# A change to a kernel

A Trainium2 kernel in Tile for eight cores. Each change is traced through the code before it is run; then its result is given, and at the end why.

## The inputs

From the reference program:

~~~python
kernel_name = 'mk_xattn_seq_d1_seqx_r2_9a43aa'
~~~

The reference program's inputs, by name, type and shape, before any split over the cores:

~~~text
x: bfloat16 [8, 512, 1024]
ctx_2048: bfloat16 [8, 512, 1024]
mask_Bx1xSxS2_ff0: bfloat16 [8, 1, 512, 512]
L0_xattn_Wq: bfloat16 [1024, 1024]
L0_xattn_bq: bfloat16 [1024]
L0_xattn_Wk: bfloat16 [1024, 256]
L0_xattn_bk: bfloat16 [256]
L0_xattn_Wv: bfloat16 [1024, 256]
L0_xattn_bv: bfloat16 [256]
L0_xattn_Wo: bfloat16 [1024, 1024]
L0_xattn_bo: bfloat16 [1024]
L0_xattn_gamma: bfloat16 [1024]
L0_xattn_beta: bfloat16 [1024]
~~~

## The kernel

This version passes the check below.

~~~python
import concourse.bass as bass
import concourse.tile as tile
from concourse import mybir
F32 = mybir.dt.float32
BF16 = mybir.dt.bfloat16
ACT = mybir.ActivationFunctionType
ALU = mybir.AluOpType
AX = mybir.AxisListType
CORES = ("core_a", "core_b", "hbm")
def input_shard_spec():
    return {
        "x": (CORES, None, None),
        "ctx_2048": (CORES, None, None),
        "mask_Bx1xSxS2_ff0": (CORES, None, None, None),
    }
def kernel(tc, ins, outs):
    nc = tc.nc
    out = outs[0]
    x = ins["x"]
    ctx = ins["ctx_2048"]
    mask = ins["mask_Bx1xSxS2_ff0"]
    Wq, bq = ins["L0_xattn_Wq"], ins["L0_xattn_bq"]
    Wk, bk = ins["L0_xattn_Wk"], ins["L0_xattn_bk"]
    Wv, bv = ins["L0_xattn_Wv"], ins["L0_xattn_bv"]
    Wo, bo = ins["L0_xattn_Wo"], ins["L0_xattn_bo"]
    gamma, beta = ins["L0_xattn_gamma"], ins["L0_xattn_beta"]
    SCALE = 1.0 / (32.0 ** 0.5)
    EPS = 1e-6
    from contextlib import ExitStack
    es = ExitStack()
    with es:
        P1 = es.enter_context(tc.sbuf_pool(name="persist", bufs=1))
        WK = es.enter_context(tc.sbuf_pool(name="work", bufs=2))
        PS_S = es.enter_context(tc.psum_pool(name="ps_s", bufs=2))
        PS_M = es.enter_context(tc.psum_pool(name="ps_m", bufs=2))
        xT = P1.tile([128, 8, 512], BF16, name="xT")
        cT = P1.tile([128, 8, 512], BF16, name="cT")
        wq = P1.tile([128, 8, 1024], BF16, name="wq")
        wqr = P1.tile([128, 8, 1024], BF16, name="wqr")
        wk = P1.tile([128, 8, 256], BF16, name="wk")
        wv = P1.tile([128, 8, 256], BF16, name="wv")
        wo = P1.tile([128, 8, 1024], BF16, name="wo")
        qT = P1.tile([128, 8, 512], BF16, name="qT")
        kT = P1.tile([128, 2, 512], BF16, name="kT")
        v1 = P1.tile([128, 4, 8, 33], BF16, name="v1")
        em = P1.tile([128, 4, 512], BF16, name="em")
        mk = P1.tile([128, 4, 512], BF16, name="mk")
        xr = P1.tile([128, 4, 1024], BF16, name="xr")
        brow = P1.tile([10, 128], BF16, name="brow")
        bqk = P1.tile([128, 10], F32, name="bqk")
        bqt, bkt = bqk[:, 0:8], bqk[:, 8:10]
        bvb = P1.tile([128, 256], BF16, name="bvb")
        bob = P1.tile([128, 1024], BF16, name="bob")
        gab = P1.tile([128, 1024], BF16, name="gab")
        beb = P1.tile([128, 1024], BF16, name="beb")
        ident = P1.tile([128, 128], BF16, name="ident")
        recip = P1.tile([128, 4, 32], F32, name="recip")
        nhalf = P1.tile([128, 1], F32, name="nhalf")
        from concourse.masks import make_identity
        make_identity(nc, ident[:])
        nc.vector.memset(nhalf[:], -0.5)
        nc.vector.memset(v1[:, :, :, 32:33], 1.0)
        nc.sync.dma_start_transpose(out=cT[:], in_=ctx[0])
        nc.scalar.dma_start(out=wk[:], in_=Wk.rearrange("(b p) n -> p b n", p=128))
        nc.sync.dma_start_transpose(out=xT[:], in_=x[0])
        nc.scalar.dma_start(out=wqr[:, :, 0:512], in_=Wq[:, 0:512].rearrange("(b p) n -> p b n", p=128))
        for a in range(2):
            nc.gpsimd.dma_start(
                out=brow[a * 4:a * 4 + 4, :].rearrange("j (g d) -> j g d", g=4),
                in_=bq[a * 512:(a + 1) * 512].rearrange("(g j d) -> j g d", g=4, j=4))
        nc.gpsimd.dma_start(out=brow[8:10, :], in_=bk.rearrange("(a r) -> a r", a=2))
        nc.scalar.dma_start(out=mk[:], in_=mask[0, 0].rearrange("(c p) s -> p c s", p=128))
        nc.scalar.dma_start(out=wv[:], in_=Wv.rearrange("(b p) n -> p b n", p=128))
        nc.scalar.dma_start(out=bvb[:], in_=bv[:].partition_broadcast(128))
        nc.scalar.dma_start(out=wqr[:, :, 512:1024], in_=Wq[:, 512:1024].rearrange("(b p) n -> p b n", p=128))
        nc.sync.dma_start(out=xr[:], in_=x[0].rearrange("(c p) n -> p c n", p=128))
        nc.sync.dma_start(out=bob[:], in_=bo[:].partition_broadcast(128))
        nc.sync.dma_start(out=wo[:], in_=Wo.rearrange("(b p) n -> p b n", p=128))
        nc.sync.dma_start(out=gab[:], in_=gamma[:].partition_broadcast(128))
        nc.sync.dma_start(out=beb[:], in_=beta[:].partition_broadcast(128))
        rmax = P1.tile([128, 4], F32, name="rmax")
        nmax = P1.tile([128, 4], F32, name="nmax")
        emn = P1.tile([128, 4, 512], BF16, name="emn")
        nc.vector.tensor_reduce(out=rmax[:], in_=mk[:], op=ALU.max, axis=AX.X)
        nc.vector.tensor_scalar(out=nmax[:], in0=rmax[:], scalar1=-1.0, scalar2=None, op0=ALU.mult)
        for lc in range(4):
            nc.scalar.activation(emn[:, lc, :], mk[:, lc, :], ACT.Exp, bias=nmax[:, lc:lc + 1], scale=1.0)
        def misc(dt=F32, n=512):
            return PS_M.tile([128, n], dt, name="misc", tag="misc")
        pb = misc(BF16, 1024)
        nc.tensor.transpose(pb[:, 0:10], brow[:], ident[0:10, 0:10])
        nc.vector.tensor_copy(out=bqk[:], in_=pb[:, 0:10])
        for hf in range(2):
            pt = misc(BF16, 1024)
            for c2 in range(2):
                for lc in range(4):
                    c = hf * 2 + c2
                    nc.tensor.transpose(pt[:, (c2 * 4 + lc) * 128:(c2 * 4 + lc + 1) * 128],
                                        emn[:, lc, c * 128:(c + 1) * 128], ident[:])
            nc.vector.tensor_copy(out=em[:, hf * 2:hf * 2 + 2, :].rearrange("p c l -> p (c l)"), in_=pt[:])
        def proj_k(a):
            ps = misc()
            for b in range(8):
                nc.tensor.matmul(ps[:], wk[:, b, a * 128:(a + 1) * 128], cT[:, b, :], start=b == 0, stop=b == 7)
            nc.vector.tensor_scalar(out=kT[:, a, :], in0=ps[:], scalar1=bkt[:, a:a + 1], scalar2=None, op0=ALU.add)
        def proj_q(a, j):
            ps = misc()
            for b in range(8):
                w = wq[:, b, a * 512 + j * 128:a * 512 + (j + 1) * 128]
                nc.tensor.matmul(ps[:], w, xT[:, b, :], start=b == 0, stop=b == 7)
            nc.vector.tensor_scalar(out=qT[:, a * 4 + j, :], in0=ps[:], scalar1=bqt[:, a * 4 + j:a * 4 + j + 1],
                                    scalar2=None, op0=ALU.add)
        def proj_v(c):
            ps = misc()
            for b in range(8):
                nc.tensor.matmul(ps[:, 0:256], cT[:, b, c * 128:(c + 1) * 128], wv[:, b, :], start=b == 0, stop=b == 7)
            nc.vector.tensor_tensor(out=v1[:, c, :, 0:32], in0=ps[:, 0:256].rearrange("p (g d) -> p g d", d=32),
                                    in1=bvb[:].rearrange("p (g d) -> p g d", d=32), op=ALU.add)
        def perm_q(a, eng):
            for b2 in range(2):
                B = slice(b2 * 4, b2 * 4 + 4)
                src = wqr[:, B, a * 512:(a + 1) * 512].rearrange("p b (g j d) -> p b g j d", g=4, j=4)
                dst = wq[:, B, a * 512:(a + 1) * 512].rearrange("p b (j g d) -> p b g j d", g=4, j=4)
                for j in range(4):
                    eng.tensor_copy(out=dst[:, :, :, j, :], in_=src[:, :, :, j, :])
        perm_q(0, nc.vector)
        perm_q(1, nc.vector)
        proj_k(0)
        for j in range(4):
            proj_q(0, j)
        for c in range(4):
            proj_v(c)
        proj_k(1)
        for j in range(4):
            proj_q(1, j)
        GROUPS = [(0, 3), (3, 6), (6, 9), (9, 12), (12, 14), (14, 16)]
        def attn_unit(lc, a, o):
            L = slice(lc * 128, (lc + 1) * 128)
            pt = WK.tile([128, 16, 512], BF16, name="pt", tag="pt")
            for (t0, t1) in GROUPS:
                sp = PS_S.tile([128, 3, 512], F32, name="sp", tag="sp")
                for t in range(t0, t1):
                    c, g = divmod(t, 4)
                    r = slice(32 * g, 32 * g + 32)
                    nc.tensor.matmul(sp[:, t - t0, :], kT[r, a, c * 128:(c + 1) * 128],
                                     qT[r, a * 4:a * 4 + 4, L], start=True, stop=True)
                nc.scalar.activation(pt[:, t0:t1, :], sp[:, 0:t1 - t0, :], ACT.Exp, scale=SCALE)
            for c in range(4):
                v = pt[:, c * 4:c * 4 + 4, :].rearrange("p g (j l) -> p (g j) l", j=4)
                e = em[:, c, L].unsqueeze(1).to_broadcast([128, 16, 128])
                eng = nc.gpsimd if c == 3 else nc.vector
                eng.tensor_tensor(out=v, in0=v, in1=e, op=ALU.mult)
            for gp in range(2):
                ps = misc()
                for hh in range(8):
                    g, j = gp * 2 + hh // 4, hh % 4
                    for c in range(4):
                        nc.tensor.matmul(ps[:, hh * 33:hh * 33 + 33],
                                         pt[:, c * 4 + g, j * 128:(j + 1) * 128], v1[:, c, a * 4 + g, :],
                                         start=c == 0, stop=c == 3)
                h0 = a * 16 + gp * 8
                pv = ps[:, 0:264].rearrange("p (h e) -> p h e", e=33)
                nc.vector.reciprocal(recip[:, lc, h0:h0 + 8], pv[:, :, 32])
                nc.vector.tensor_tensor(out=o[:, h0 * 32:(h0 + 8) * 32].rearrange("p (h d) -> p h d", d=32),
                                        in0=pv[:, :, 0:32],
                                        in1=recip[:, lc, h0:h0 + 8].unsqueeze(2).to_broadcast([128, 8, 32]),
                                        op=ALU.mult)
        def out_chunk(lc, o):
            tp = misc(BF16, 1024)
            for b in range(8):
                nc.tensor.transpose(tp[:, b * 128:(b + 1) * 128], o[:, b * 128:(b + 1) * 128], ident[:])
            oT = WK.tile([128, 8, 128], BF16, name="oT", tag="oT")
            nc.vector.tensor_copy(out=oT[:].rearrange("p b l -> p (b l)"), in_=tp[:])
            y = WK.tile([128, 1024], F32, name="y", tag="y")
            xb = WK.tile([128, 1024], F32, name="xb", tag="xb")
            nc.gpsimd.tensor_tensor(out=xb[:], in0=xr[:, lc, :], in1=bob[:], op=ALU.add)
            st = WK.tile([128, 2, 6], F32, name="st", tag="st")
            for n in range(2):
                N = slice(n * 512, (n + 1) * 512)
                ps = misc()
                for b in range(8):
                    nc.tensor.matmul(ps[:], oT[:, b, :], wo[:, b, N], start=b == 0, stop=b == 7)
                nc.vector.tensor_tensor(out=y[:, N], in0=ps[:], in1=xb[:, N], op=ALU.add)
                nc.vector.bn_stats(out=st[:, n, :], in_=y[:, N])
            mv = WK.tile([128, 2], F32, name="mv", tag="mv")
            nc.vector.bn_aggr(out=mv[:], in_=st[:].rearrange("p a b -> p (a b)"))
            ve = WK.tile([128, 1], F32, name="ve", tag="ve")
            nc.vector.tensor_scalar(out=ve[:], in0=mv[:, 1:2], scalar1=EPS, scalar2=None, op0=ALU.add)
            rs = WK.tile([128, 1], F32, name="rs", tag="rs")
            nc.gpsimd.tensor_tensor(out=rs[:], in0=ve[:], in1=nhalf[:], op=ALU.pow)
            yo = WK.tile([128, 1024], BF16, name="yo", tag="yo")
            z = yo
            nc.vector.tensor_scalar(out=z[:], in0=y[:], scalar1=mv[:, 0:1], scalar2=rs[:],
                                    op0=ALU.subtract, op1=ALU.mult)
            nc.vector.tensor_tensor(out=z[:], in0=z[:], in1=gab[:], op=ALU.mult)
            nc.vector.tensor_tensor(out=yo[:], in0=z[:], in1=beb[:], op=ALU.add)
            return yo
        for lc in range(4):
            o = WK.tile([128, 1024], BF16, name="o", tag="o")
            for a in range(2):
                attn_unit(lc, a, o)
            yo = out_chunk(lc, o)
            every = WK.tile([128, 8, 1024], BF16, name="every", tag="every")
            with tc.collective(replica_groups=[list(range(8))], shared_outs=[every[:]], sems=1) as cc:
                (recv,) = cc.sems
                inc = cc.remote_dma_broadcast_einops(every[:], yo[:], remote_sem=recv,
                                                     repeat="R p f -> S p R f")
                cc.wait_inc(recv, inc, acquire=[every[:]])
            nc.sync.dma_start(out=out[:, lc * 128:(lc + 1) * 128, :].rearrange("r p f -> p r f"),
                              in_=every[:])
~~~

## The check

Each version is built for the chip and then run in the instruction-level simulator with its race detector on. The run must end, and the outputs must be finite and agree with the reference within bounds. A version can fail by a data race, a semaphore race, a deadlock, NaN or inf, wrong values, a read of memory that it has not written, or a refusal by the build. The simulator fills memory that was never written with NaN and refuses most reads of bytes that still belong to an earlier tile. Tile gives a tile its slot at its first write; tiles of one tag take their slots in the order in which the code first writes them, while other ready work may be reordered; a deadlock over slots is found when the kernel is built. The race detector takes semaphore waits and drains, with what follows from them, as order. Queue order serves between TensorE's matmuls and transposes, except in the row-tile case below; on another engine it does not order a compute instruction's write after an earlier compute instruction's read, whatever the distance. It also counts as data races, when nothing orders them, two engines on one PSUM bank and 32-partition quadrant, reads included; two matmuls from different row tiles of one tiling mode into one bank and quadrant; and two Pool instructions in which different Q7 cores both read or both write the same 16 partitions, the cores being counted from each operand's start partition. A wait on an engine's compute instruction covers its earlier compute instructions. Most reads of SBUF or PSUM bytes last written under another tensor's name are refused, padding included.

## Change 1, to the kernel above

~~~diff
--- before.py
+++ after.py
@@ -1,11 +1,19 @@
 import concourse.bass as bass
 import concourse.tile as tile
 from concourse import mybir
+from concourse.libnrt import (
+    PhysicalAddress,
+    get_dma_mask_from_physical,
+    logical_to_physical_core_id,
+)
+from concourse.masks import make_identity
+from contextlib import ExitStack
 F32 = mybir.dt.float32
 BF16 = mybir.dt.bfloat16
 ACT = mybir.ActivationFunctionType
 ALU = mybir.AluOpType
 AX = mybir.AxisListType
+ENG = mybir.EngineType
 CORES = ("core_a", "core_b", "hbm")
 def input_shard_spec():
     return {
@@ -26,17 +34,16 @@
     gamma, beta = ins["L0_xattn_gamma"], ins["L0_xattn_beta"]
     SCALE = 1.0 / (32.0 ** 0.5)
     EPS = 1e-6
-    from contextlib import ExitStack
     es = ExitStack()
     with es:
         P1 = es.enter_context(tc.sbuf_pool(name="persist", bufs=1))
         WK = es.enter_context(tc.sbuf_pool(name="work", bufs=2))
-        PS_S = es.enter_context(tc.psum_pool(name="ps_s", bufs=2))
-        PS_M = es.enter_context(tc.psum_pool(name="ps_m", bufs=2))
+        PT = es.enter_context(tc.sbuf_pool(name="ptp", bufs=10))
+        PS_S = es.enter_context(tc.psum_pool(name="ps_s", bufs=5))
+        PS_M = es.enter_context(tc.psum_pool(name="ps_m", bufs=3))
         xT = P1.tile([128, 8, 512], BF16, name="xT")
         cT = P1.tile([128, 8, 512], BF16, name="cT")
         wq = P1.tile([128, 8, 1024], BF16, name="wq")
-        wqr = P1.tile([128, 8, 1024], BF16, name="wqr")
         wk = P1.tile([128, 8, 256], BF16, name="wk")
         wv = P1.tile([128, 8, 256], BF16, name="wv")
         wo = P1.tile([128, 8, 1024], BF16, name="wo")
@@ -44,7 +51,6 @@
         kT = P1.tile([128, 2, 512], BF16, name="kT")
         v1 = P1.tile([128, 4, 8, 33], BF16, name="v1")
         em = P1.tile([128, 4, 512], BF16, name="em")
-        mk = P1.tile([128, 4, 512], BF16, name="mk")
         xr = P1.tile([128, 4, 1024], BF16, name="xr")
         brow = P1.tile([10, 128], BF16, name="brow")
         bqk = P1.tile([128, 10], F32, name="bqk")
@@ -56,41 +62,51 @@
         ident = P1.tile([128, 128], BF16, name="ident")
         recip = P1.tile([128, 4, 32], F32, name="recip")
         nhalf = P1.tile([128, 1], F32, name="nhalf")
-        from concourse.masks import make_identity
+        rmax = P1.tile([128, 4], F32, name="rmax")
+        nmax = P1.tile([128, 4], F32, name="nmax")
+        arena = P1.tile([128, 28, 1024], BF16, name="arena")
+        wqr = arena[:, 0:8, :]
+        mk = arena[:, 8:10, :].rearrange("p a n -> p (a n)").rearrange("p (c s) -> p c s", c=4)
+        emn = arena[:, 10:12, :].rearrange("p a n -> p (a n)").rearrange("p (c s) -> p c s", c=4)
         make_identity(nc, ident[:])
         nc.vector.memset(nhalf[:], -0.5)
         nc.vector.memset(v1[:, :, :, 32:33], 1.0)
-        nc.sync.dma_start_transpose(out=cT[:], in_=ctx[0])
-        nc.scalar.dma_start(out=wk[:], in_=Wk.rearrange("(b p) n -> p b n", p=128))
-        nc.sync.dma_start_transpose(out=xT[:], in_=x[0])
-        nc.scalar.dma_start(out=wqr[:, :, 0:512], in_=Wq[:, 0:512].rearrange("(b p) n -> p b n", p=128))
+        def wview(W, c0, c1, b0=0, b1=8):
+            return W[b0 * 128:b1 * 128, c0:c1].rearrange("(b p) n -> p b n", p=128)
         for a in range(2):
             nc.gpsimd.dma_start(
                 out=brow[a * 4:a * 4 + 4, :].rearrange("j (g d) -> j g d", g=4),
                 in_=bq[a * 512:(a + 1) * 512].rearrange("(g j d) -> j g d", g=4, j=4))
         nc.gpsimd.dma_start(out=brow[8:10, :], in_=bk.rearrange("(a r) -> a r", a=2))
-        nc.scalar.dma_start(out=mk[:], in_=mask[0, 0].rearrange("(c p) s -> p c s", p=128))
-        nc.scalar.dma_start(out=wv[:], in_=Wv.rearrange("(b p) n -> p b n", p=128))
+        nc.sync.dma_start_transpose(out=cT[:, :, 0:256], in_=ctx[0, 0:256])
+        nc.scalar.dma_start(out=wk[:, :, 0:128], in_=wview(Wk, 0, 128))
+        nc.scalar.dma_start(out=wqr[:, 0:4, 0:512], in_=wview(Wq, 0, 512, 0, 4))
+        nc.scalar.dma_start(out=wqr[:, 4:8, 0:512], in_=wview(Wq, 0, 512, 4, 8))
+        nc.sync.dma_start_transpose(out=xT[:, :, 0:256], in_=x[0, 0:256])
+        nc.scalar.dma_start(out=mk, in_=mask[0, 0].rearrange("(c p) s -> p c s", p=128))
+        nc.sync.dma_start_transpose(out=cT[:, :, 256:512], in_=ctx[0, 256:512])
+        nc.scalar.dma_start(out=wv[:], in_=wview(Wv, 0, 256))
         nc.scalar.dma_start(out=bvb[:], in_=bv[:].partition_broadcast(128))
-        nc.scalar.dma_start(out=wqr[:, :, 512:1024], in_=Wq[:, 512:1024].rearrange("(b p) n -> p b n", p=128))
+        nc.scalar.dma_start(out=wk[:, :, 128:256], in_=wview(Wk, 128, 256))
+        nc.sync.dma_start(out=wqr[:, :, 512:1024], in_=wview(Wq, 512, 1024))
+        nc.sync.dma_start_transpose(out=xT[:, :, 256:512], in_=x[0, 256:512])
         nc.sync.dma_start(out=xr[:], in_=x[0].rearrange("(c p) n -> p c n", p=128))
         nc.sync.dma_start(out=bob[:], in_=bo[:].partition_broadcast(128))
-        nc.sync.dma_start(out=wo[:], in_=Wo.rearrange("(b p) n -> p b n", p=128))
+        nc.sync.dma_start(out=wo[:], in_=wview(Wo, 0, 1024))
         nc.sync.dma_start(out=gab[:], in_=gamma[:].partition_broadcast(128))
         nc.sync.dma_start(out=beb[:], in_=beta[:].partition_broadcast(128))
-        rmax = P1.tile([128, 4], F32, name="rmax")
-        nmax = P1.tile([128, 4], F32, name="nmax")
-        emn = P1.tile([128, 4, 512], BF16, name="emn")
-        nc.vector.tensor_reduce(out=rmax[:], in_=mk[:], op=ALU.max, axis=AX.X)
-        nc.vector.tensor_scalar(out=nmax[:], in0=rmax[:], scalar1=-1.0, scalar2=None, op0=ALU.mult)
-        for lc in range(4):
-            nc.scalar.activation(emn[:, lc, :], mk[:, lc, :], ACT.Exp, bias=nmax[:, lc:lc + 1], scale=1.0)
         def misc(dt=F32, n=512):
             return PS_M.tile([128, n], dt, name="misc", tag="misc")
-        pb = misc(BF16, 1024)
-        nc.tensor.transpose(pb[:, 0:10], brow[:], ident[0:10, 0:10])
-        nc.vector.tensor_copy(out=bqk[:], in_=pb[:, 0:10])
-        for hf in range(2):
+        def bias_prep():
+            pb = misc(BF16, 1024)
+            nc.tensor.transpose(pb[:, 0:10], brow[:], ident[0:10, 0:10])
+            nc.vector.tensor_copy(out=bqk[:], in_=pb[:, 0:10])
+        def mask_exp():
+            nc.vector.tensor_reduce(out=rmax[:], in_=mk, op=ALU.max, axis=AX.X)
+            nc.vector.tensor_scalar(out=nmax[:], in0=rmax[:], scalar1=-1.0, scalar2=None, op0=ALU.mult)
+            for lc in range(4):
+                nc.scalar.activation(emn[:, lc, :], mk[:, lc, :], ACT.Exp, bias=nmax[:, lc:lc + 1], scale=1.0)
+        def mask_t(hf):
             pt = misc(BF16, 1024)
             for c2 in range(2):
                 for lc in range(4):
@@ -98,90 +114,103 @@
                     nc.tensor.transpose(pt[:, (c2 * 4 + lc) * 128:(c2 * 4 + lc + 1) * 128],
                                         emn[:, lc, c * 128:(c + 1) * 128], ident[:])
             nc.vector.tensor_copy(out=em[:, hf * 2:hf * 2 + 2, :].rearrange("p c l -> p (c l)"), in_=pt[:])
-        def proj_k(a):
+        def perm_q(a, b2, eng):
+            B = slice(b2 * 4, b2 * 4 + 4)
+            src = wqr[:, B, a * 512:(a + 1) * 512].rearrange("p b (g j d) -> p b g j d", g=4, j=4)
+            dst = wq[:, B, a * 512:(a + 1) * 512].rearrange("p b (j g d) -> p b g j d", g=4, j=4)
+            for j in range(4):
+                eng.tensor_copy(out=dst[:, :, :, j, :], in_=src[:, :, :, j, :])
+        def evict_bias(dst, src, b, eng):
+            if eng == "act":
+                nc.scalar.activation(dst, src, ACT.Identity, bias=b, scale=1.0)
+            else:
+                nc.vector.tensor_scalar(out=dst, in0=src, scalar1=b, scalar2=None, op0=ALU.add)
+        def proj_k(a, h, eng="dve"):
+            H = slice(h * 256, h * 256 + 256)
             ps = misc()
             for b in range(8):
-                nc.tensor.matmul(ps[:], wk[:, b, a * 128:(a + 1) * 128], cT[:, b, :], start=b == 0, stop=b == 7)
-            nc.vector.tensor_scalar(out=kT[:, a, :], in0=ps[:], scalar1=bkt[:, a:a + 1], scalar2=None, op0=ALU.add)
-        def proj_q(a, j):
+                nc.tensor.matmul(ps[:, 0:256], wk[:, b, a * 128:(a + 1) * 128], cT[:, b, H], start=b == 0, stop=b == 7)
+            evict_bias(kT[:, a, H], ps[:, 0:256], bkt[:, a:a + 1], eng)
+        def proj_q(a, j, h, eng="dve"):
+            H = slice(h * 256, h * 256 + 256)
             ps = misc()
             for b in range(8):
-                w = wq[:, b, a * 512 + j * 128:a * 512 + (j + 1) * 128]
-                nc.tensor.matmul(ps[:], w, xT[:, b, :], start=b == 0, stop=b == 7)
-            nc.vector.tensor_scalar(out=qT[:, a * 4 + j, :], in0=ps[:], scalar1=bqt[:, a * 4 + j:a * 4 + j + 1],
-                                    scalar2=None, op0=ALU.add)
+                nc.tensor.matmul(ps[:, 0:256], wq[:, b, a * 512 + j * 128:a * 512 + (j + 1) * 128], xT[:, b, H],
+                                 start=b == 0, stop=b == 7)
+            evict_bias(qT[:, a * 4 + j, H], ps[:, 0:256], bqt[:, a * 4 + j:a * 4 + j + 1], eng)
         def proj_v(c):
             ps = misc()
             for b in range(8):
                 nc.tensor.matmul(ps[:, 0:256], cT[:, b, c * 128:(c + 1) * 128], wv[:, b, :], start=b == 0, stop=b == 7)
             nc.vector.tensor_tensor(out=v1[:, c, :, 0:32], in0=ps[:, 0:256].rearrange("p (g d) -> p g d", d=32),
                                     in1=bvb[:].rearrange("p (g d) -> p g d", d=32), op=ALU.add)
-        def perm_q(a, eng):
-            for b2 in range(2):
-                B = slice(b2 * 4, b2 * 4 + 4)
-                src = wqr[:, B, a * 512:(a + 1) * 512].rearrange("p b (g j d) -> p b g j d", g=4, j=4)
-                dst = wq[:, B, a * 512:(a + 1) * 512].rearrange("p b (j g d) -> p b g j d", g=4, j=4)
-                for j in range(4):
-                    eng.tensor_copy(out=dst[:, :, :, j, :], in_=src[:, :, :, j, :])
-        perm_q(0, nc.vector)
-        perm_q(1, nc.vector)
-        proj_k(0)
-        for j in range(4):
-            proj_q(0, j)
-        for c in range(4):
-            proj_v(c)
-        proj_k(1)
-        for j in range(4):
-            proj_q(1, j)
-        GROUPS = [(0, 3), (3, 6), (6, 9), (9, 12), (12, 14), (14, 16)]
-        def attn_unit(lc, a, o):
+        pts = {}
+        def burst(lc, a, c):
             L = slice(lc * 128, (lc + 1) * 128)
-            pt = WK.tile([128, 16, 512], BF16, name="pt", tag="pt")
-            for (t0, t1) in GROUPS:
-                sp = PS_S.tile([128, 3, 512], F32, name="sp", tag="sp")
-                for t in range(t0, t1):
-                    c, g = divmod(t, 4)
-                    r = slice(32 * g, 32 * g + 32)
-                    nc.tensor.matmul(sp[:, t - t0, :], kT[r, a, c * 128:(c + 1) * 128],
-                                     qT[r, a * 4:a * 4 + 4, L], start=True, stop=True)
-                nc.scalar.activation(pt[:, t0:t1, :], sp[:, 0:t1 - t0, :], ACT.Exp, scale=SCALE)
-            for c in range(4):
-                v = pt[:, c * 4:c * 4 + 4, :].rearrange("p g (j l) -> p (g j) l", j=4)
-                e = em[:, c, L].unsqueeze(1).to_broadcast([128, 16, 128])
-                eng = nc.gpsimd if c == 3 else nc.vector
-                eng.tensor_tensor(out=v, in0=v, in1=e, op=ALU.mult)
-            for gp in range(2):
-                ps = misc()
-                for hh in range(8):
-                    g, j = gp * 2 + hh // 4, hh % 4
-                    for c in range(4):
-                        nc.tensor.matmul(ps[:, hh * 33:hh * 33 + 33],
-                                         pt[:, c * 4 + g, j * 128:(j + 1) * 128], v1[:, c, a * 4 + g, :],
-                                         start=c == 0, stop=c == 3)
-                h0 = a * 16 + gp * 8
-                pv = ps[:, 0:264].rearrange("p (h e) -> p h e", e=33)
-                nc.vector.reciprocal(recip[:, lc, h0:h0 + 8], pv[:, :, 32])
-                nc.vector.tensor_tensor(out=o[:, h0 * 32:(h0 + 8) * 32].rearrange("p (h d) -> p h d", d=32),
-                                        in0=pv[:, :, 0:32],
-                                        in1=recip[:, lc, h0:h0 + 8].unsqueeze(2).to_broadcast([128, 8, 32]),
-                                        op=ALU.mult)
-        def out_chunk(lc, o):
+            pt = PT.tile([128, 4, 512], BF16, name="pt", tag="pt")
+            pts[lc, a, c] = pt
+            sps = []
+            for g in range(4):
+                sp = PS_S.tile([128, 512], F32, name="sp", tag="sp")
+                r = slice(32 * g, 32 * g + 32)
+                nc.tensor.matmul(sp[:], kT[r, a, c * 128:(c + 1) * 128],
+                                 qT[r, a * 4:a * 4 + 4, L], start=True, stop=True)
+                sps.append(sp)
+            for g in range(4):
+                nc.scalar.activation(pt[:, g, :], sps[g][:], ACT.Exp, scale=SCALE)
+            v = pt[:].rearrange("p g (j l) -> p (g j) l", j=4)
+            e = em[:, c, L].unsqueeze(1).to_broadcast([128, 16, 128])
+            eng = nc.gpsimd if c == 0 else nc.vector
+            eng.tensor_tensor(out=v, in0=v, in1=e, op=ALU.mult)
+        os_ = {}
+        def pv(lc, a, gp):
+            if a == 0 and gp == 0:
+                os_[lc] = WK.tile([128, 1024], BF16, name="o", tag="o")
+            o = os_[lc]
+            ps = misc()
+            for hh in range(8):
+                g, j = gp * 2 + hh // 4, hh % 4
+                for c in range(4):
+                    nc.tensor.matmul(ps[:, hh * 33:hh * 33 + 33],
+                                     pts[lc, a, c][:, g, j * 128:(j + 1) * 128], v1[:, c, a * 4 + g, :],
+                                     start=c == 0, stop=c == 3)
+            h0 = a * 16 + gp * 8
+            pvv = ps[:, 0:264].rearrange("p (h e) -> p h e", e=33)
+            nc.vector.reciprocal(recip[:, lc, h0:h0 + 8], pvv[:, :, 32])
+            nc.vector.tensor_tensor(out=o[:, h0 * 32:(h0 + 8) * 32].rearrange("p (h d) -> p h d", d=32),
+                                    in0=pvv[:, :, 0:32],
+                                    in1=recip[:, lc, h0:h0 + 8].unsqueeze(2).to_broadcast([128, 8, 32]),
+                                    op=ALU.mult)
+        oTs, ys, sts = {}, {}, {}
+        def otr(lc, a):
+            if a == 0:
+                oTs[lc] = WK.tile([128, 8, 128], BF16, name="oT", tag="oT")
             tp = misc(BF16, 1024)
-            for b in range(8):
-                nc.tensor.transpose(tp[:, b * 128:(b + 1) * 128], o[:, b * 128:(b + 1) * 128], ident[:])
-            oT = WK.tile([128, 8, 128], BF16, name="oT", tag="oT")
-            nc.vector.tensor_copy(out=oT[:].rearrange("p b l -> p (b l)"), in_=tp[:])
-            y = WK.tile([128, 1024], F32, name="y", tag="y")
-            xb = WK.tile([128, 1024], F32, name="xb", tag="xb")
-            nc.gpsimd.tensor_tensor(out=xb[:], in0=xr[:, lc, :], in1=bob[:], op=ALU.add)
-            st = WK.tile([128, 2, 6], F32, name="st", tag="st")
-            for n in range(2):
-                N = slice(n * 512, (n + 1) * 512)
-                ps = misc()
-                for b in range(8):
-                    nc.tensor.matmul(ps[:], oT[:, b, :], wo[:, b, N], start=b == 0, stop=b == 7)
-                nc.vector.tensor_tensor(out=y[:, N], in0=ps[:], in1=xb[:, N], op=ALU.add)
-                nc.vector.bn_stats(out=st[:, n, :], in_=y[:, N])
+            for b in range(4):
+                nc.tensor.transpose(tp[:, b * 128:(b + 1) * 128],
+                                    os_[lc][:, a * 512 + b * 128:a * 512 + (b + 1) * 128], ident[:])
+            nc.vector.tensor_copy(out=oTs[lc][:, a * 4:a * 4 + 4, :].rearrange("p b l -> p (b l)"), in_=tp[:, 0:512])
+        ops = {}
+        def oproj(lc, n, b0, b1):
+            N = slice(n * 512, (n + 1) * 512)
+            if b0 == 0:
+                ops[lc, n] = misc()
+            ps = ops[lc, n]
+            for b in range(b0, b1):
+                nc.tensor.matmul(ps[:], oTs[lc][:, b, :], wo[:, b, N], start=b == 0, stop=b == 7)
+            if b1 < 8:
+                return
+            if n == 0:
+                ys[lc] = WK.tile([128, 1024], BF16, name="y", tag="y")
+                sts[lc] = WK.tile([128, 2, 6], F32, name="st", tag="st")
+            y, st = ys[lc], sts[lc]
+            nc.vector.tensor_tensor(out=y[:, N], in0=ps[:], in1=xr[:, lc, N], op=ALU.add)
+            nc.vector.bn_stats(out=st[:, n, :], in_=y[:, N])
+            if n == 1:
+                finish(lc)
+        rank0 = {}
+        def finish(lc):
+            y, st = ys[lc], sts[lc]
             mv = WK.tile([128, 2], F32, name="mv", tag="mv")
             nc.vector.bn_aggr(out=mv[:], in_=st[:].rearrange("p a b -> p (a b)"))
             ve = WK.tile([128, 1], F32, name="ve", tag="ve")
@@ -189,22 +218,113 @@
             rs = WK.tile([128, 1], F32, name="rs", tag="rs")
             nc.gpsimd.tensor_tensor(out=rs[:], in0=ve[:], in1=nhalf[:], op=ALU.pow)
             yo = WK.tile([128, 1024], BF16, name="yo", tag="yo")
-            z = yo
-            nc.vector.tensor_scalar(out=z[:], in0=y[:], scalar1=mv[:, 0:1], scalar2=rs[:],
+            nc.vector.tensor_scalar(out=yo[:], in0=y[:], scalar1=mv[:, 0:1], scalar2=rs[:],
                                     op0=ALU.subtract, op1=ALU.mult)
-            nc.vector.tensor_tensor(out=z[:], in0=z[:], in1=gab[:], op=ALU.mult)
-            nc.vector.tensor_tensor(out=yo[:], in0=z[:], in1=beb[:], op=ALU.add)
-            return yo
-        for lc in range(4):
-            o = WK.tile([128, 1024], BF16, name="o", tag="o")
-            for a in range(2):
-                attn_unit(lc, a, o)
-            yo = out_chunk(lc, o)
-            every = WK.tile([128, 8, 1024], BF16, name="every", tag="every")
-            with tc.collective(replica_groups=[list(range(8))], shared_outs=[every[:]], sems=1) as cc:
-                (recv,) = cc.sems
-                inc = cc.remote_dma_broadcast_einops(every[:], yo[:], remote_sem=recv,
-                                                     repeat="R p f -> S p R f")
-                cc.wait_inc(recv, inc, acquire=[every[:]])
-            nc.sync.dma_start(out=out[:, lc * 128:(lc + 1) * 128, :].rearrange("r p f -> p r f"),
-                              in_=every[:])
+            nc.vector.tensor_tensor(out=yo[:], in0=yo[:], in1=gab[:], op=ALU.mult)
+            nc.vector.tensor_tensor(out=yo[:], in0=yo[:], in1=beb[:], op=ALU.add)
+            send(lc, yo)
+        coll = {}
+        def send(lc, yo):
+            cc = coll["cc"]
+            sem = cc.sems[lc]
+            R = slice(lc * 128, (lc + 1) * 128)
+            for arm in tc.SwitchCoreId([ENG.Pool, ENG.SP], n=256):
+                rank = arm.logical % 8
+                root = logical_to_physical_core_id(arm.logical - rank, arm.node_id_4, trn_type="TRN2")
+                if rank != 0:
+                    pa = PhysicalAddress.from_phys(root, node_id=arm.node_id_4)
+                    slot = (rank - 1) * 4 + lc
+                    cc.remote_dma(
+                        arena[:, slot, :], yo[:], remote_sem=sem, pid=pa.pnc, routing_id=pa.rid,
+                        dma_engine_mask=get_dma_mask_from_physical(arm.pa.phys, root))
+                else:
+                    inc = 0
+                    for r in range(1, 8):
+                        src = logical_to_physical_core_id(arm.logical + r, arm.node_id_4, trn_type="TRN2")
+                        inc += bin(get_dma_mask_from_physical(src, root)).count("1")
+                    av = arena[:].rearrange("p (r c) n -> p r c n", c=4)[:, :, lc, :]
+                    if lc == 0:
+                        cc.wait_entry_barrier(synchronizes=[arena[:]])
+                    nc.sync.dma_start(out=out[0, R, :], in_=yo[:])
+                    cc.wait_inc(sem, inc, acquire=[av])
+                    nc.sync.dma_start(out=out[1:8, R, :].rearrange("r p f -> p r f"), in_=av)
+        units = [(0, 0), (1, 0), (0, 1), (1, 1), (2, 0), (2, 1), (3, 0), (3, 1)]
+        bursts = [(lc, a, c) for lc, a in units for c in range(4)]
+        work = []
+        def add(cost, after, f, *args):
+            work.append((cost, after, f, args))
+        for c in range(4):
+            add(1.1, 0, proj_v, c)
+        add(1.1, 0, proj_k, 1, 0)
+        add(1.1, 0, proj_k, 1, 1)
+        for j in range(4):
+            add(1.1, 0, proj_q, 1, j, 0)
+        for gp in range(2):
+            add(0.85, 5, pv, 0, 0, gp)
+        for gp in range(2):
+            add(0.85, 9, pv, 1, 0, gp)
+        for j in range(4):
+            add(1.1, 0, proj_q, 0, j, 1)
+        for gp in range(2):
+            add(0.85, 13, pv, 0, 1, gp)
+        add(0.3, 14, otr, 0, 0)
+        for j in range(2):
+            add(1.1, 0, proj_q, 1, j, 1)
+        add(0.3, 14, otr, 0, 1)
+        for n in range(2):
+            add(2.1, 15, oproj, 0, n, 0, 8)
+        for j in range(2, 4):
+            add(1.1, 0, proj_q, 1, j, 1)
+        for gp in range(2):
+            add(0.85, 17, pv, 1, 1, gp)
+        add(0.3, 18, otr, 1, 0)
+        for gp in range(2):
+            add(0.85, 21, pv, 2, 0, gp)
+        add(0.3, 18, otr, 1, 1)
+        for n in range(2):
+            add(2.1, 19, oproj, 1, n, 0, 8)
+        for gp in range(2):
+            add(0.85, 25, pv, 2, 1, gp)
+        add(0.3, 25, otr, 2, 0)
+        add(0.3, 26, otr, 2, 1)
+        for n in range(2):
+            add(2.1, 26, oproj, 2, n, 0, 8)
+        for gp in range(2):
+            add(0.85, 29, pv, 3, 0, gp)
+        add(0.3, 30, otr, 3, 0)
+        for n in range(2):
+            add(1.05, 30, oproj, 3, n, 0, 4)
+        for gp in range(2):
+            add(0.85, 32, pv, 3, 1, gp)
+        add(0.3, 32, otr, 3, 1)
+        for n in range(2):
+            add(1.05, 32, oproj, 3, n, 4, 8)
+        with tc.manual_schedule(engines={ENG.PE}):
+            for b2 in range(2):
+                perm_q(0, b2, nc.vector)
+            bias_prep()
+            proj_k(0, 0)
+            mask_exp()
+            for j in range(4):
+                proj_q(0, j, 0, "act" if j % 2 else "dve")
+            proj_k(0, 1)
+            mask_t(0)
+            mask_t(1)
+            burst(*bursts[0])
+            for b2 in range(2):
+                perm_q(1, b2, nc.vector)
+            for lc in range(4):
+                nc.gpsimd.tensor_tensor(out=xr[:, lc, :], in0=xr[:, lc, :], in1=bob[:], op=ALU.add)
+            coll["cc"] = es.enter_context(
+                tc.collective(replica_groups=[list(range(8))], shared_outs=[arena[:]], sems=4))
+            total = sum(w[0] for w in work)
+            done, wi = 0.0, 0
+            for k in range(1, 33):
+                target = total * k / 32.0
+                while wi < len(work) and (k == 32 or (done < target and work[wi][1] <= k - 1)):
+                    cost, after, f, args = work[wi]
+                    f(*args)
+                    done += cost
+                    wi += 1
+                if k < 32:
+                    burst(*bursts[k])
~~~

### Trace

1. The diff, hunk by hunk.
 - Imports: core-id and DMA-mask helpers, `ENG`.
 - Pools: new `PT` (10 slots); `PS_S` 2→5; `PS_M` 2→3. `wqr`, `mk`, `emn` become views of `arena` [128, 28, 1024] BF16.
 - Loads: transposes halved along s, `Wq` and `Wk` split, some queues changed.
 - `bias_prep`, `mask_exp` and `mask_t` become functions, `perm_q` takes `b2`; `proj_k` and `proj_q` work on 256 columns, some evicted by ScalarE.
 - `attn_unit` becomes `burst` (one context block) and `pv`; `sp` is one bank.
 - `out_chunk` becomes `otr`, `oproj`, `finish`; `y` is BF16, `xb` is replaced by an in-place add into `xr`.
 - The broadcast becomes `send`: seven ranks write into rank 0's `arena`, and rank 0 alone writes `out`.
 - A `work` list interleaves 32 bursts under `manual_schedule` on PE.

2. SBUF space, in bytes per partition. Persistent without arena: xT, cT, qT and xr 32768; wq and wo 32768; wk, wv and em 12288; kT 2048, v1 2112; bob, gab and beb 6144; bvb 512, brow and ident 512, recip 512, small ones about 150. That is about 89.8K. Arena adds 57344, making about 147.2K. `PT` is 10 × 4096 = 40960. `WK` is 2 × (four tiles of 2048 plus small ones), about 16.6K. The total is near 204.7K bytes of about 212,800 usable. It fits by about 8 KB; the old version summed to about 208.7K.

3. PSUM. `sp` is 512 × 4 = 2048 bytes, one bank; 5 + 3 = 8 banks. `misc(BF16, 1024)` is also 2048. It fits exactly.

4. Row tiles. In `burst` each g uses `r = slice(32 * g, 32 * g + 32)`, a different row tile. Do two reach one bank unordered? Each g has its own `sp` tile, thus its own bank. With five slots, the second burst's g=0 takes the fifth bank and g=1 reuses a bank of g=0. That reuse waits for `nc.scalar.activation(pt[:, g, :], sps[g][:], ...)`, which itself waited for the first matmul. Ordered.

5. Does each burst find its operands? Burst 0 is (0,0,0): `proj_k(0, 0)`, `proj_k(0, 1)`, four `proj_q(0, j, 0)`, `mask_t(0)`, `mask_t(1)` all precede. The list costs 52.6 in total, 1.644 per k.
 - k=1: two `proj_v`. k=3: the last `proj_v` and `proj_k(1, 0)`. k=4: `proj_k(1, 1)`. k=5: q(1,0,0) and q(1,1,0). k=6: q(1,2,0). k=7: q(1,3,0), then `pv(0, 0, 0)` (5 ≤ 6). k=8: `pv(0, 0, 1)`, done = 12.7.
 - Burst 8 is the first with a=1, issued at the end of k=8. Its kT and qT halves were written by k=7.
 - k=10: `pv(1, 0, *)`, q(0,0,1), q(0,1,1); k=11: the other two. Burst 16, unit (2,0), columns 256:384, comes at the end of k=16. Written.
 - q(1,0,1) and q(1,1,1) fall at k=15; q(1,2,1) at k=17; q(1,3,1) at k=18 (28.6 < 29.59). Burst 20, unit (2,1), is at the end of k=20. Written.
 No burst reads an unwritten half.

6. Does `pv` find its `pts`? At step k bursts 0..k−1 exist. Unit 2 needs 8..11 and has gate 13; unit 4 needs 16..19, gate 21; unit 6 needs 24..27, gate 29; the last needs 28..31 and runs only at k=32. All dictionary entries and writes exist. `v1` is full after k=3, its ones column from the early memset.

7. Does the ten-slot `pt` tag deadlock with PE fixed in code order? Bursts 10–13 need unit 0 released: its `pv` ends at k=8. Bursts 14–17 need unit 1: k=10. Bursts 18–21 need unit 2: k=14. Bursts 22–25 need unit 3: `pv(1, 1, *)` at k=19. Bursts 26–29 need unit 4: k=22. Bursts 30 and 31 need unit 5: k=26. In every case the releasing matmuls precede on PE.

8. `misc` with three slots. At k=31 `oproj(3, 0, 0, 4)` and `oproj(3, 1, 0, 4)` hold two open tiles. At k=32 `pv(3, 1, 0)`, `pv(3, 1, 1)` and `otr(3, 1)` each need one before `oproj(3, n, 4, 8)` closes the first two. Would strict rotation put `pv(3, 1, 1)` on a held slot? Slots come from a free pool, so the third bank serves all three in turn, each freed by its VectorE read. No cycle. The open groups keep their bits, since `first_mm` clears only its own bank, as the Trainium skill's PSUM page states.

9. Other two-slot tags. `o(2)` begins at k=22 and needs `otr(0, 1)` at k=15. `o(3)` at k=30 needs `otr(1, 1)` at k=22. `oT(2)` at k=26 needs `oproj(0, ...)` at k=16; `oT(3)` at k=31 needs `oproj(1, ...)` at k=22. `y`, `st` and `yo` follow the same order.

10. Engine legality. GpSimd's `tensor_tensor` calls touch `xr`, `bob`, `pt`, `em`, `ve`, `nhalf`, `rs`: all SBUF. `evict_bias` on ScalarE reads PSUM with an F32 [128,1] bias. The `oproj` add has one PSUM input. The in-place `xr` add starts at partition 0, so each Q7 core stays on its own partitions.

11. Precision. `y` and `xr` + `bob` are rounded to BF16 before the normalisation. Each rounding is about 2^-9 relative, the size of the rounding `yo` already has; the statistics stay F32. Wrong values are unlikely.

12. Arena reuse across cores. Slots are `(rank - 1) * 4 + lc`, 0..27, so peers overwrite `wqr` (0–7), `mk` (8–9), `emn` (10–11) on rank 0. Can they arrive before rank 0 has read these? `perm_q(0, ...)`, `perm_q(1, ...)`, `mask_exp()` and `mask_t` are all traced before `tc.collective(... shared_outs=[arena[:]] ...)`, and nothing reads those views afterwards. Readiness thus covers them, if `remote_dma` waits for the entry barrier in each arm. Rank 0, which does not send, calls `wait_entry_barrier(synchronizes=[arena[:]])`. The sending arms have no explicit wait, as the old broadcast had none; the builder's lines are not printed.

13. Receive. `av` is [128, 7, 1024], slots lc, lc+4, ..., lc+24, matching `out[1:8, R, :]` rearranged to p r f. Each lc has its own semaphore, awaited once for the sum of all seven senders' engine counts, so no partial mixture can satisfy it. `sems=4` matches. Whether one `remote_dma` adds exactly one per mask bit rests on the helper, not printed; sender and receiver use the same function with (source, root).

14. Deadlock across cores: rank 0 blocks in `wait_inc` for peers, but from rank 0 peers need only its entry signal. No cycle. The collective is entered last on `es`, so it leaves before the pools.

15. Output on ranks 1–7: they never write `out`, where all ranks did before. If the check reads every core's copy, NaN appears. The printed lines declare no output sharding, so which copy is read is not shown. The explicit gathering to rank 0 is consistent with one copy being read.

16. Weighing. Schedule, slots, banks and local dependencies close by count. The riskiest new access is the peers' write into rank 0's `arena` over `wqr`; it closes on the collective being entered after `perm_q(1, b2, nc.vector)`. What remains is unseen: the copy of `out` that is read, the sending arms' barrier, and the increment count. The forecast is a pass, with NaN in unwritten outputs, then a race on the arena, as the leading alternatives.

Verdict before the run: it passes the check (chance of passing: 70 in 100).

### Result

The version passed the check.

## Why change 1 passed

A near version read memory that it had not written, or went out of bounds:

~~~text
concourse.bass_interp.WorkerFailure: Worker process crashed during simulation: 1 (exit code 1), 2 (exit code 1), 3 (exit code 1), 4 (exit code 1), 5 (exit code 1), 6 (exit code 1), 7 (exit code 1), 8 (exit code 1)
Worker 1 raised RuntimeError: Attempt to read data for sbuf tensor em_118 (id: 15) accessed memory that's uninitialized
(The other workers' errors are in this exception's `raised`, and on stderr.)
~~~

From that version to this one:

~~~diff
--- before.py
+++ after.py
@@ -309,7 +309,7 @@
                 proj_q(0, j, 0, "act" if j % 2 else "dve")
             proj_k(0, 1)
-            burst(*bursts[0])
             mask_t(0)
             mask_t(1)
+            burst(*bursts[0])
             for b2 in range(2):
                 perm_q(1, b2, nc.vector)
~~~

`burst` multiplies the scores by the mask: `eng.tensor_tensor(out=v, in0=v, in1=e, op=ALU.mult)`, with `e = em[:, c, L]`. The only writer of `em` is the `tensor_copy` at the end of `mask_t(hf)`, which fills contexts `hf * 2` and `hf * 2 + 1`. Tile draws its dependencies from traced order, so a reader waits only for writers traced before it. That rule is the language's.

The printed version traces `mask_t(0)`, `mask_t(1)`, then `burst(*bursts[0])`. Burst 0 is `(0, 0, 0)` and reads `em[:, 0, 0:128]`, which `mask_t(0)` writes; both halves are traced before any reader.

The near version differs only in tracing `burst(*bursts[0])` before the two `mask_t` calls. Its multiply, on GpSimd since `c == 0`, then has no earlier writer of `em`, and the later copy becomes a write that follows the read. Its message names `em_118` as uninitialized; the reader is this multiply, since only `burst` reads `em` and every other burst is traced after `mask_t`. Workers 1 to 8 all stopped.

The old kernel ran its mask transposes inline ahead of every `attn_unit`. Making them functions is what left the order to the call list.

On a chip. No chip run of this version is shown, and a pass in the simulator leaves that open.

The trace in hindsight. The forecast was right. Step 5 decided it, listing `mask_t(0)` and `mask_t(1)` among what precedes burst 0, though step 16 ranked the arena as riskier. Its total of 52.6 and the trips recount, as do the slot releases of steps 7 and 9.

Step 14 is false: "Rank 0 blocks in `wait_inc` for peers". By default `cc.wait_inc` executes nothing and holds no engine; later accesses of `av`, here the DMA to `out[1:8, R, :]`, wait for the count.

Steps 12, 13 and 15 rested on unprinted lines: the sending arms' barrier, the mask-bit count, and which copy of `out` is read. The pass settles all three for this check.

To carry over. When inline preparation becomes functions called from a hand-ordered list, check for each tile read that the call writing those bytes is traced before the first call reading them.
